# A change to a kernel

A Trainium2 kernel in raw Bass. Each change is traced through the code before it is run; then its result is given, and at the end why.

## The inputs

From the reference program:

~~~python
kernel_name = 'mk_sandwich_d1_jaxref_r8_4fcaf9'
~~~

The reference program's inputs, by name, type and shape:

~~~text
L0_attn_x: float32 [32, 256, 128]
L0_attn_in_proj_w: float32 [128, 512]
L0_attn_conv_w: float32 [256, 1, 3]
L0_attn_conv_b: float32 [256]
L0_attn_x_proj_w: float32 [256, 288]
L0_attn_dt_proj_w: float32 [256, 256]
L0_attn_dt_proj_b: float32 [256]
L0_attn_out_proj_w: float32 [256, 128]
L0_attn_A_log: float32 [256, 16]
L0_attn_D_param: float32 [256]
L0_ffn_gate_w: float32 [16, 128]
L0_ffn_Wg: float32 [16, 256, 128]
L0_ffn_Wu: float32 [16, 256, 128]
L0_ffn_Wd: float32 [16, 128, 256]
L0_ffn_Ws_g: float32 [256, 128]
L0_ffn_Ws_u: float32 [256, 128]
L0_ffn_Ws_d: float32 [128, 256]
~~~

## The kernel

This version passes the check below. Parts that the changes do not touch are left out, as marked.

~~~python
from contextlib import ExitStack
import numpy as np
import concourse.bass as bass
from concourse import mybir
F32 = mybir.dt.float32
BF16 = mybir.dt.bfloat16
ALU = mybir.AluOpType
ACT = mybir.ActivationFunctionType
AX = mybir.AxisListType
P = 128
EPS = 1e-5
LOG = "natural_log"
LOG_EXP = "natural_log_exp_and_others"
def build(nc, a, out):
    B, S, DM = a["x"].shape
    TOK = B * S
    TILES = TOK // P
    DI = a["w_z"].shape[1]
    H2 = DI // P
    NG = DI // 64
    NSP = 8
    PAIRS = B // 2
    N = 2 * S
    CH = N // P
    STEPS = H2 * 4
    ITEMS = 2 * STEPS
    SPI = 2
    x_v = a["x"].rearrange("b (c p) d -> p (b c) d", p=P)
    out_v = out.rearrange("b (c p) d -> p (b c) d", p=P)
    bc_rows = nc.dram_tensor("bc_rows", (2, 32, N), F32, kind="Internal").ap()
    with ExitStack() as top:
        def sb(name, shape, dt=F32, ctx=top):
            return ctx.enter_context(nc.sbuf_tensor(name, shape, dt))
        def sem(name, ctx=top):
            return ctx.enter_context(nc.semaphore(name))
        X = sb("X", [P, TILES, DM])
        ident = sb("ident", [P, P])
        stats = sb("stats", [P, TILES, 6])
        mv = sb("mv", [P, TILES, 2])
        lnv = sb("lnv", [P, TILES])
        rstd = sb("rstd", [P, TILES])
        eps = sb("eps", [P, 1])
        xhT = sb("xhT", [P, B, S + 2])
        O = xhT[:, :, 0:S].rearrange("p b (c d) -> p b c d", d=DM)
        x_back = [sem(f"x_back{i}") for i in range(2)]
        mamba(nc, a, X, xhT, O, ident, stats, mv, lnv, rstd, eps, x_v, bc_rows, x_back,
              dict(B=B, S=S, DM=DM, TILES=TILES, DI=DI, H2=H2, NG=NG, NSP=NSP, PAIRS=PAIRS, N=N,
                   CH=CH, STEPS=STEPS, ITEMS=ITEMS, SPI=SPI))
        experts(nc, a, X, O, xhT, ident, eps, out_v, x_back, dict(B=B, S=S, DM=DM, TILES=TILES))
def mamba(nc, a, X, xhT, O, ident, stats, mv, lnv, rstd, eps, x_v, bc_rows, x_back, k):
    B, S, DM, TILES, DI, H2, NG = (k[n] for n in ("B", "S", "DM", "TILES", "DI", "H2", "NG"))
# ... lines 52 to 58 stand in the diff
            return ctx.enter_context(nc.sbuf_tensor(name, shape, dt))
        def sem(name):
            return ctx.enter_context(nc.semaphore(name))
        w_z = sb("w_z", [P, DI])
        w_conv = sb("w_conv", [P, 3, DI])
        conv_b = sb("conv_b", [P, H2])
        w_delta = sb("w_delta", [P, 2, DI])
        w_bc = sb("w_bc", [P, 2, 32])
        dt_b = sb("dt_b", [P, H2])
        w_out = sb("w_out", [P, 2, DM])
        decay = sb("decay", [P, NG * NSP])
        dskip = sb("dskip", [P, H2])
        neg_ident = sb("neg_ident", [P, P])
        zeros = sb("zeros", [P, 2 * SPI, 1])
        skip_diag = sb("skip_diag", [P, H2, P])
        fold = sb("fold", [P, 64])
        uz = sb("uz", [P, 2, 4, N])
        dd = sb("dd", [P, 2, H2, N])
        delta, absx = dd[:, 0], dd[:, 1]
        relux = sb("relux", [P, H2, N])
        logx = sb("logx", [P, H2, N])
        dup = sb("dup", [P, 2, 2, H2, 2, N])
        bcf = sb("bcf", [32, N])
        b_dup = sb("b_dup", [P, 2, NSP, N])
        c_dup = X[:].rearrange("p (k t) d -> p k (t d)", k=2).rearrange("p k (s n) -> p k s n", s=NSP)
        states = sb("states", [P, RING, SPI, N])
        da = ctx.enter_context(nc.psum_tensor("da", [P, 3, SPI, N], F32))
        yp = ctx.enter_context(nc.psum_tensor("yp", [P, N], F32))
        mp = ctx.enter_context(nc.psum_tensor("mp", [P, N], F32))
        xh = dup[:, 1, 0].rearrange("p h g (c d) -> p (h g) c d", d=DM)
        w_xdT = dup[:, 1, 1, 0, 0, :].rearrange("p (k n) -> p k n", k=2)
        w_dt = dup[:, 1, 1, 0, 1, :].rearrange("p (k n) -> p k n", k=2)
        w_rest = dup[:, 1, 1, 1].rearrange("p g n -> p (g n)")
        w_u = w_rest[:, 0:DI]
# ... lines 93 to 95 left out
        QT, QP = TILES // 4, PAIRS // 4
# ... lines 97 to 102 left out
        id_zero = sem("id_zero")
        id_ready = sem("id_ready")
        pads_ready = sem("pads_ready")
        eps_ready = sem("eps_ready")
        exp_ready = sem("exp_ready")
        decay_ready = sem("decay_ready")
        wc_ready = sem("wc_ready")
        skip_ready = sem("skip_ready")
        wp_ready = sem("wp_ready")
        wd_ready = sem("wd_ready")
        stats_ready = sem("stats_ready")
        mv_ready = sem("mv_ready")
        ln_ready = sem("ln_ready")
        rstd_ready = sem("rstd_ready")
        xh_ready = sem("xh_ready")
        tp_ready = sem("tp_ready")
        tp_free = sem("tp_free")
        da_ready = sem("da_ready")
        dbu_ready = sem("dbu_ready")
        scan_done = sem("scan_done")
        hc_dve = sem("hc_dve")
        hc_pool = sem("hc_pool")
        sum_done = sem("sum_done")
        gate_done = sem("gate_done")
        mp_ready = sem("mp_ready")
        mp_free = sem("mp_free")
        silu_done = sem("silu_done")
        sp_exp = sem("sp_exp")
        sp_one = sem("sp_one")
        sp_log = sem("sp_log")
        sp_lost = sem("sp_lost")
        sp_sum = sem("sp_sum")
        zeros_set = sem("zeros_set")
        delta_ready = sem("delta_ready")
        du_ready = sem("du_ready")
        rows_out = [sem(f"rows_out{i}") for i in range(2)]
        b_in = [sem(f"b_in{i}") for i in range(2)]
# ... lines 140 to 146 stand in the diff
            if is_at(n, 0):
                return 9 + stage - (stage > OUT)
            if is_at(n, PAIRS - 1):
                return 8 * n + 6
            return 8 * n + 8 + stage
        def over_pairs(eng, body):
            body(0, 0, 0, True, False)
            with eng.Fori(0, (PAIRS - 4) // 2) as j:
                body(2 * j + 1, 1, j, False, False)
                body(2 * j + 2, 0, j + 1, False, False)
            for n in range(PAIRS - 3, PAIRS):
                body(n, n % 2, n // 2, False, n == PAIRS - 1)
        def item(i):
            return i // 8, SPI * (i % 8 // 2), i % 2
        ON_POOL = (1, 4, 7, 10, 13)
        POOL_C = len(ON_POOL)
        DVE_C = ITEMS - POOL_C
        BUFFER = (0, 1, 2, 0, 1, 2, 0, 2, 0, 2, 0, 1, 2, 0, 1, 2)
        SOFT, SOFT_FIRST, BEFORE_SOFT, AFTER_SOFT = 1, 2, 4, 11
        def on_pool(i):
            return i in ON_POOL
        def pool_c(n, i):
            return POOL_C * n + sum(j <= i for j in ON_POOL)
        def dve_c(n, i):
            return DVE_C * n + i + 1 - sum(j <= i for j in ON_POOL)
        def user_before(i):
            j = i - 1
            while BUFFER[j % ITEMS] != BUFFER[i]:
                j -= 1
            return j
        def soft(m):
            return da[:, SOFT_FIRST if is_at(m, 0) else SOFT]
# ... lines 179 to 185 stand in the diff
                if not (isinstance(no, int) and no == 0):
                    pe.wait_ge(mp_free, no)
                u = uz[:, 1 - par, 2:4, :]
                if stage in (CONV0, CONV1):
                    h = stage - CONV0
                    for tap in range(3):
                        last = nc.tensor.matmul(mp[:].rearrange("p (b t) -> p b t", b=2),
                                                w_conv[:, tap, h * P:(h + 1) * P],
                                                xhT[:, bass.ds(2 * m, 2), tap:tap + S], start=(tap == 0), stop=(tap == 2))
                elif stage in (Z0, Z1):
                    h = stage - Z0
                    last = nc.tensor.matmul(mp[:].rearrange("p (b t) -> p b t", b=2),
                                            w_z[:, h * P:(h + 1) * P],
                                            xhT[:, bass.ds(2 * m, 2), 1:S + 1], start=True, stop=True)
                elif stage in (DELTA0, DELTA1):
                    h = stage - DELTA0
                    pe.wait_ge(silu_done, m + 1)
                    for c in range(2):
                        last = nc.tensor.matmul(mp[:], w_delta[:, c, h * P:(h + 1) * P], u[:, c, :],
                                                start=(c == 0), stop=(c == 1))
                elif stage == BC:
                    for c in range(2):
                        last = nc.tensor.matmul(mp[0:32, :], w_bc[:, c, :], u[:, c, :], start=(c == 0), stop=(c == 1))
                last.then_inc(mp_ready, 1)
            def output(m, par, no):
                pe.wait_ge(mp_free, no)
                pe.wait_ge(gate_done, 2 * m + 2)
                for c in range(CH):
                    for h in range(H2):
                        last = nc.tensor.matmul(mp[:, c * DM:(c + 1) * DM], uz[:, par, h, c * P:(c + 1) * P],
                                                w_out[:, h, :], start=(h == 0), stop=(h == 1))
                last.then_inc(mp_ready, 1)
            def sums(m, par, step):
                h, q = step // 4, step % 4
                if q == 0:
                    if not (is_at(m, 0) and h == 0):
                        pe.wait_ge(gate_done, 2 * m + h)
                    nc.tensor.matmul(yp[:], skip_diag[:, h, :], uz[:, 1 - par, 2 + h, :], start=True, stop=False,
                                     skip_group_check=True)
                pe.wait_ge(hc_dve, dve_c(m, 2 * step + 1))
                if on_pool(2 * step) or on_pool(2 * step + 1):
                    pe.wait_ge(hc_pool, pool_c(m, 2 * step + 1))
                for s in range(SPI):
                    for i in range(2):
                        last = nc.tensor.matmul(yp[64 * i:64 * i + 64, :], fold[:], states[:, (2 * step + i) % RING, s, :],
                                                start=False, stop=(q == 3 and s == SPI - 1), skip_group_check=True)
                last.then_inc(sum_done, 1)
            def softplus(m):
                pe.wait_ge(sp_lost, m + 1)
                for h in range(H2):
                    nc.tensor.matmul(soft(m)[:, h, :], neg_ident[:], logx[:, h, :], start=False, stop=False,
                                     skip_group_check=True)
                    last = nc.tensor.matmul(soft(m)[:, h, :], neg_ident[:], relux[:, h, :], start=False, stop=True,
                                            skip_group_check=True)
                last.then_inc(sp_sum, 1)
            def turn(q):
                for n in range(QP * q, QP * q + QP):
                    pe.wait_ge(xh_ready, CH * (n + 1))
                    if n >= 4:
                        pe.wait_ge(tp_free, n - 3)
                    for c in range(CH):
                        last = nc.tensor.transpose(tp[:, n % 4, c * P:(c + 1) * P], xh[:, n % 4, c, :], ident[:])
                    last.then_inc(tp_ready, 1)
            pe.wait_ge(id_ready, 1)
            turn(0)
            pe.wait_ge(w_loaded, SMALL)
            pe.wait_ge(wc_ready, 1)
            pe.wait_ge(pads_ready, 2)
            pe.wait_ge(tp_free, 1)
            project(CONV0, 0, 0, before(CONV0))
            project(CONV1, 0, 0, before(CONV1))
            for c in range(2):
                for r in range(2):
                    last = nc.tensor.matmul(wp[:, c, 0:DI], w_xdT[:, r, c * P:(c + 1) * P], w_dt[:, r, :],
                                            start=(r == 0), stop=(r == 1))
            last.then_inc(wp_ready, 1)
            pe.wait_ge(wd_ready, 1)
            project(DELTA0, 0, 0, before(DELTA0))
            project(DELTA1, 0, 0, before(DELTA1))
            project(BC, 0, 0, before(BC))
            pe.wait_ge(skip_ready, H2 + 2)
            softplus(0)
            turn(1)
            project(Z0, 0, 0, before(Z0))
            turn(2)
            project(Z1, 0, 0, before(Z1))
            turn(3)
            for no, stage in enumerate((CONV0, CONV1)):
                project(stage, 1, 1, len(BEFORE) + no)
# ... lines 275 to 284 stand in the diff
                            output(n - 1, 1 - par, no)
                    elif s in (CONV0, CONV1):
                        if not is_at(n, PAIRS - 2, PAIRS - 1):
# ... lines 288 to 297 stand in the diff
        @block.scalar
        def _(act):
            def free(n, i):
                if on_pool(i):
                    act.wait_ge(scan_done, ITEMS * n + i + 1)
                else:
                    act.wait_ge(hc_dve, dve_c(n, i))
            def decays(n, par, uses, first, last, i):
                h, s0, g = item(i)
                factors = da[:, BUFFER[i]]
                if i in (0, 8):
                    act.wait_ge(dup_in[par][i // 8], 64 * uses + 64)
                j = user_before(i)
                if not (first and j < 0):
                    if i == AFTER_SOFT and not last:
                        act.wait_ge(du_ready, n + 2)
                    elif j >= 0:
                        free(n, j)
                    else:
                        free(n - 1, j + ITEMS)
                if (first and j < 0) or i == AFTER_SOFT or not on_pool(j % ITEMS):
                    nc.scalar.activation(first_columns(factors), zeros[:], ACT.Copy)
                src = dup[:, par, 0, h, g, :].rearrange("p (b t) -> p b t", b=2)
                for s in range(SPI):
                    col = (2 * h + g) * NSP + s0 + s
                    ins = nc.scalar.activation(factors[:, s, :].rearrange("p (b t) -> p b t", b=2)[:, :, 1:S], src[:, :, 1:S],
                                               ACT.Exp, scale=decay[:, col:col + 1])
                ins.then_inc(da_ready, 1)
            def evacuate(stage, m, par, no):
                act.wait_ge(mp_ready, no + 1)
                if stage in (CONV0, CONV1):
                    h = stage - CONV0
                    last = nc.scalar.activation(uz[:, 1 - par, 2 + h, :], mp[:], ACT.Identity, bias=conv_b[:, h:h + 1])
                elif stage in (Z0, Z1):
                    last = nc.scalar.activation(uz[:, par, stage - Z0, :], mp[:], ACT.Copy)
                elif stage in (DELTA0, DELTA1):
                    h = stage - DELTA0
                    nc.scalar.activation(absx[:, h, :], mp[:], ACT.Abs, bias=dt_b[:, h:h + 1])
                    last = nc.scalar.activation(relux[:, h, :], mp[:], ACT.Relu, bias=dt_b[:, h:h + 1])
                elif stage == OUT:
                    last = nc.scalar.activation(O[:, bass.ds(2 * m, 2)], mp[:].rearrange("p (b c d) -> p b c d", b=2, d=DM),
                                                ACT.Copy)
                last.then_inc(mp_free, 1)
# ... lines 341 to 343 left out
            def log(m):
                if not is_at(m, 0):
# ... lines 346 to 350 left out
            def softplus(m):
                act.wait_ge(sp_sum, m + 1)
                nc.scalar.activation(delta, soft(m), ACT.Copy, scale=-1.0).then_inc(delta_ready, 1)
            def parts(m, par, uses, no):
                act.wait_ge(mp_ready, no + 1)
                if not is_at(m, 0):
                    act.wait_ge(rows_out[1 - par], 16 * (uses + par))
# ... lines 358 to 370 left out
            act.dma_start(conv_rows, a["conv_w"].unsqueeze(0).broadcast_to([P, 3, DI])).then_inc(conv_loaded, 16)
# ... lines 372 to 377 left out
            evacuate(CONV0, 0, 0, before(CONV0))
            evacuate(CONV1, 0, 0, before(CONV1))
# ... lines 380 to 383 left out
            nc.scalar.preload_act_table_set(LOG_EXP)
            inverse(1, QT, TILES)
            evacuate(DELTA0, 0, 0, before(DELTA0))
            evacuate(DELTA1, 0, 0, before(DELTA1))
            negative_exp(0, before(DELTA1))
            log(0)
            parts(0, 0, 0, before(BC))
            softplus(0)
            turned(1)
            evacuate(Z0, 0, 0, before(Z0))
            turned(2)
            evacuate(Z1, 0, 0, before(Z1))
            turned(3)
            evacuate(CONV0, 1, 1, len(BEFORE))
            act.wait_ge(tp_free, PAIRS)
            act.wait_ge(decay_ready, 2)
            act.wait_ge(zeros_set, 1)
            def body(n, par, uses, first, last):
                nxt = uses + par if not isinstance(n, int) else (n + 1) // 2
                for s in range(STEPS):
                    for i in (2 * s, 2 * s + 1):
                        decays(n, par, uses, first, last, i)
                        if i == 6 and not last:
                            log(n + 1)
                    no = place(n, s - 1)
                    if s == 0:
                        if last:
                            act.wait_ge(mp_free, 8 * n + 6)
                            nc.scalar.activation(uz[:, par, 0:2, :], uz[:, par, 0:2, :], ACT.Silu).then_inc(silu_done, 1)
                        else:
                            evacuate(CONV1, n + 1, 1 - par, 8 if first else 8 * n + 7)
                            act.wait_ge(mp_free, 9 if first else 8 * n + 8)
                            nc.scalar.activation(uz[:, par, :, :], uz[:, par, :, :], ACT.Silu).then_inc(silu_done, 1)
                        nc.scalar.preload_act_table_set(LOG_EXP)
# ... lines 418 to 430 stand in the diff
                            act.wait_ge(dup_in[par][1], 64 * uses + 64)
                        evacuate(s - 1, n + 1, 1 - par, no)
                        if s == DELTA1 + 1:
                            negative_exp(n + 1, no)
            over_pairs(act, body)
            evacuate(OUT, PAIRS - 1, (PAIRS - 1) % 2, 8 * (PAIRS - 1) + 7)
            act.wait_ge(mp_free, 8 * (PAIRS - 1) + 8)
        @block.gpsimd
# ... lines 439 to 446 stand in the diff
            nc.gpsimd.memset(ident[:], 0.0).then_inc(id_zero, 1)
            pool.wait_ge(id_zero, 1)
            nc.gpsimd.affine_select(out=ident[:], in_=ident[:], compare_op=ALU.not_equal, fill=1.0,
                                    base=0, pattern=[[-1, P]], channel_multiplier=1).then_inc(id_ready, 1)
            nc.gpsimd.memset(xhT[:, :, 0:1], 0.0).then_inc(pads_ready, 1)
            nc.gpsimd.memset(xhT[:, :, SP1 - 1:SP1], 0.0).then_inc(pads_ready, 1)
            nc.gpsimd.memset(zeros[:], 0.0).then_inc(zeros_set, 1)
            def body(n, par, uses, first, last):
                for i in range(ITEMS):
                    h, s0, g = item(i)
                    if i in (0, 8):
                        pool.wait_ge(dup_in[par][h], 64 * uses + 64)
                    if i == 0:
                        pool.wait_ge(b_in[par], 32 * uses + 32)
                    if i % 2 == 0 and not (first and i < RING):
                        pool.wait_ge(sum_done, STEPS * n + (i - RING) // 2 + 1)
                    nc.gpsimd.tensor_tensor(states[:, i % RING], b_dup[:, par, s0:s0 + SPI, :],
                                            dup[:, par, 1, h, g, :].unsqueeze(1).broadcast_to([P, SPI, N]),
                                            ALU.mult).then_inc(dbu_ready, 1)
                    if on_pool((i - LAG) % ITEMS):
                        if i >= LAG:
                            times_c(n, par, uses, i - LAG)
                        elif not first:
                            times_c(n - 1, 1 - par, 0, i - LAG + ITEMS)
            over_pairs(pool, body)
            for i in ON_POOL:
                if i >= ITEMS - LAG:
                    times_c(PAIRS - 1, (PAIRS - 1) % 2, 0, i)
        @block.vector
        def _(dve):
            def times_c(n, par, i):
                s0 = item(i)[1]
                dve.wait_ge(scan_done, ITEMS * n + i + 1)
                nc.vector.tensor_tensor(states[:, i % RING], da[:, BUFFER[i]], c_dup[:, par, s0:s0 + SPI, :], ALU.mult
# ... lines 481 to 488 left out
            def gate(n, par, h):
                dve.wait_ge(sum_done, STEPS * n + 4 * h + 4)
# ... lines 491 to 506 left out
                                                ALU.subtract, ALU.mult).then_inc(xh_ready, 1)
            nc.vector.memset(eps[:], EPS).then_inc(eps_ready, 1)
            dve.wait_ge(x_in[0], 16)
            statistics(0, QT)
            dve.wait_ge(w_loaded, SMALL)
            nc.vector.tensor_scalar(decay[:], decay[:], 60.0, None, ALU.min).then_inc(decay_ready, 1)
            dve.wait_ge(conv_loaded, 16)
            nc.vector.tensor_tensor(w_conv[:], conv_rows, w_u.unsqueeze(1).broadcast_to([P, 3, DI]), ALU.mult
                                    ).then_inc(wc_ready, 1)
            dve.wait_ge(id_ready, 1)
            for h in range(H2):
                nc.vector.tensor_scalar(skip_diag[:, h, :], ident[:], dskip[:, h:h + 1], None, ALU.mult).then_inc(skip_ready, 1)
            nc.vector.tensor_scalar(neg_ident[:], ident[:], -1.0, None, ALU.mult).then_inc(skip_ready, 1)
            nc.vector.tensor_tensor(fold[:], ident[:, 0:64], ident[:, 64:P], ALU.add).then_inc(skip_ready, 1)
            dve.wait_ge(rstd_ready, 1)
            norm(0)
            dve.wait_ge(exp_ready, 1)
            nc.vector.tensor_scalar(decay[:], decay[:], -1.0, None, ALU.mult).then_inc(decay_ready, 1)
            for i in range(1, 4):
                dve.wait_ge(x_in[i], 16)
                statistics(i * QT, (i + 1) * QT)
            dve.wait_ge(rstd_ready, 2)
            norm(1)
            lost(0)
            inputs(0, 0)
            norm(2)
            norm(3)
            def body(n, par, uses, first, last):
                for i in range(ITEMS):
                    ring, factors = states[:, i % RING], da[:, BUFFER[i]]
                    dve.wait_ge(da_ready, ITEMS * n + i + 1)
                    dve.wait_ge(dbu_ready, ITEMS * n + i + 1)
                    to = ring if on_pool(i) else factors
                    nc.vector.tensor_tensor_scan(to.rearrange("p s t -> p (s t)"), factors.rearrange("p s t -> p (s t)"),
                                                 ring.rearrange("p s t -> p (s t)"),
# ... lines 542 to 549 stand in the diff
                        gate(n - 1, 1 - par, 1)
                    if i == 6 and not last:
                        lost(n + 1)
                    if i == 9 and not last:
                        inputs(n + 1, 1 - par)
                    if i == 11:
                        gate(n, par, 0)
            over_pairs(dve, body)
            times_c(PAIRS - 1, (PAIRS - 1) % 2, ITEMS - 1)
            gate(PAIRS - 1, (PAIRS - 1) % 2, 1)
            dve.wait_ge(gate_done, 2 * PAIRS)
        @block.sync
# ... lines 562 to 570 stand in the diff
                        for sh in range(2):
# ... lines 572 to 585 stand in the diff
                    sp.wait_ge(xh_ready, TILES // 2 * (m + 1))
# ... lines 587 to 593 stand in the diff
                    sp.wait_ge(w_loaded, SMALL)
                sp.dma_start(X[:, i * QT:(i + 1) * QT, :], x_v[:, i * QT:(i + 1) * QT, :]).then_inc(x_in[i], 16)
            spread(0, 0, 0)
            spread(1, 1, 0)
            with sp.Fori(0, (PAIRS - 2) // 2) as j:
                spread(2 * j + 2, 0, j + 1)
                spread(2 * j + 3, 1, j + 1)
# ... lines 601 to 607 stand in the diff
                sp.wait_ge(hc_pool, POOL_C * (PAIRS - 1 + i))
                sp.dma_start(X[:, half, :], x_v[:, half, :]).then_inc(x_back[i], 16)
def experts(nc, a, X, O, xhT, ident, eps, out_v, x_back, k):
    B, S, DM, TILES = (k[n] for n in ("B", "S", "DM", "TILES"))
    E, F = a["wgT"].shape[1:]
    CAP = int(S * 2.0 / E)
    FH = F // P
    PAIRS, N, CH = B // 2, 2 * S, 2 * S // P
    GB = P // E
    GROUPS = B // GB
    SLOTS = E * CAP
    EG = SLOTS // P
    Y = O
    with ExitStack() as ctx:
        def sb(name, shape, dt=F32, c=ctx):
            return c.enter_context(nc.sbuf_tensor(name, shape, dt))
        def ps(name, shape, c):
            return c.enter_context(nc.psum_tensor(name, shape, F32))
        def sems(c, *names):
            return [c.enter_context(nc.semaphore(n)) for n in names]
        mvf = sb("mvf", [P, TILES, 2])
        rstdf = sb("rstdf", [P, TILES])
        gate_wT = sb("gate_wT", [P, E])
        wsgT = sb("wsgT", [P, F])
        wsuT = sb("wsuT", [P, F])
        wsdT = sb("wsdT", [P, FH, DM])
        mask_e = sb("mask_e", [P, E])
        mask_b = sb("mask_b", [P, GB])
        pick_b = sb("pick_b", [P, GB, P], BF16)
        row_t = sb("row_t", [P, S])
        col_t = sb("col_t", [P, 2])
        idx_x = sb("idx_x", [P, GROUPS, SLOTS], BF16)
        slot_i = sb("slot_i", [P, EG, GROUPS, GB])
        slot_w = sb("slot_w", [P, EG, GROUPS, GB])
        def normed(dve, dst, t):
            return nc.vector.tensor_scalar(dst, X[:, bass.ds(t, 1), :], mvf[:, bass.ds(t, 1), 0], rstdf[:, bass.ds(t, 1)],
                                           ALU.subtract, ALU.mult)
        with ExitStack() as c:
            G4 = 4
            GP, GT = PAIRS // G4, TILES // G4
# ... lines 648 to 655 left out
            hT = sb("hT", [P, GP, N], c=c)
            gl = sb("gl", [P, FH, N], c=c)
            hs = sb("hs", [P, FH, N], c=c)
            tp, lp, yp = ps("tp3", [P, N], c), ps("lp3", [P, N], c), ps("yp3", [P, N], c)
            gp, up = ps("gp", [P, FH, N], c), ps("up", [P, FH, N], c)
# ... lines 661 to 671 left out
            me = mask_e[:].unsqueeze(2).broadcast_to([P, E, CAP])
# ... lines 673 to 686 left out
                with eng.Fori(0, G4 - 2) as j:
                    body(j + 1)
            LAST = range(PAIRS - GP, PAIRS)
            @block.sync
            def _(sp):
                for tile, name in ((gate_wT, "gate_wT"), (wsgT, "wsgT"), (wsuT, "wsuT"), (wsdT, "wsdT")):
                    sp.dma_start(tile[:], a[name]).then_inc(wf_loaded, 16)
            @block.gpsimd
            def _(pool):
                nc.gpsimd.memset(mask_e[:], 0.0).then_inc(ones_set, 1)
                nc.gpsimd.memset(mask_b[:], 1.0).then_inc(ones_set, 1)
                nc.gpsimd.iota(i_t[:], pattern=[[1, S]], base=0, channel_multiplier=0).then_inc(iota_ready, 1)
                nc.gpsimd.iota(i_p[:], pattern=[[P, 2]], base=0, channel_multiplier=1).then_inc(iota_ready, 1)
                pool.wait_ge(ones_set, 2)
                nc.gpsimd.affine_select(out=mask_b[:], in_=mask_b[:], compare_op=ALU.is_ge, fill=0.0, base=0,
                                        pattern=[[-E, GB]], channel_multiplier=1).then_inc(masks_ready, 1)
                pool.wait_ge(masks_ready, 1)
                nc.gpsimd.affine_select(out=mask_b[:], in_=mask_b[:], compare_op=ALU.is_ge, fill=0.0, base=E - 1,
                                        pattern=[[E, GB]], channel_multiplier=-1).then_inc(masks_ready, 1)
                for n in range(GB):
                    if n:
                        pool.wait_ge(masks_ready, n + 2)
                    nc.gpsimd.affine_select(out=mask_e[:], in_=mask_e[:], compare_op=ALU.not_equal, fill=1.0,
                                            base=-E * n, pattern=[[-1, E]], channel_multiplier=1).then_inc(masks_ready, 1)
                for half in range(2):
                    pool.wait_ge(x_back[half], 16)
                    with pool.Fori(half * PAIRS // 2, (half + 1) * PAIRS // 2) as n:
                        pool.wait_ge(on_ready, CH * n + CH)
                        gx = X[:, bass.ds(CH * n, CH), :].rearrange("p (b c) d -> p b c d", c=2)
                        nc.gpsimd.tensor_tensor(gx, gx, O[:, bass.ds(2 * n, 2)], ALU.add).then_inc(x_ready, 1)
                for g in range(GROUPS):
                    pool.wait_ge(found, GROUPS * (CAP // 8 - 1) + g + 1)
                    nc.gpsimd.tensor_tensor(w_x[:, g].rearrange("p (e c) -> p e c", e=E), me,
                                            best[:, g].unsqueeze(1).broadcast_to([P, E, CAP]), ALU.mult).then_inc(w_expanded, 1)
# ... lines 721 to 726 stand in the diff
                    act.wait_ge(l_ready, g + 1)
                    nc.scalar.activation(r[:, bass.ds(g * GT, GT)], lno[:, l, bass.ds(g * GT, GT)], ACT.Exp,
                                         scale=-0.5).then_inc(r_ready, 1)
                def inverse_o(g):
                    inverse(g, mvo, rstdo, 0, mo_ready, lo_ready, ro_ready)
                def inverse_x(g):
                    inverse(g, mvf, rstdf, 1, mx_ready, lx_ready, rx_ready)
                def turned(n, i):
                    act.wait_ge(tp_ready, n + 1)
                    if not is_at(n, 0, 1, 2, 3):
                        act.wait_ge(up_ready, FH * (n - 3))
                    nc.scalar.activation(hT[:, i, :], tp[:], ACT.Copy).then_inc(hT_ready, 1)
                def gelus(n):
                    for h in range(FH):
                        act.wait_ge(gp_ready, FH * n + h + 1)
                        if not is_at(n, 0):
                            act.wait_ge(hs_ready, FH * (n - 1) + h + 1)
                        nc.scalar.activation(gl[:, h], gp[:, h], ACT.Gelu).then_inc(gl_ready, 1)
                def evacuate(n):
                    act.wait_ge(yp_ready, n + 1)
                    nc.scalar.activation(Y[:, bass.ds(2 * n, 2)], yp[:].rearrange("p (b c d) -> p b c d", b=2, d=DM),
                                         ACT.Copy).then_inc(yp_free, 1)
                def body(g):
                    for i in range(GP):
                        n = GP * g + i
                        gelus(n)
                        if i == 1:
                            inverse_o(g + 1)
                        if i < 3:
                            turned(n + 1, i + 1)
                            evacuate(n)
                        else:
                            inverse_x(g + 1)
                            evacuate(n)
# ... lines 761 to 774 left out
                act.wait_ge(yp_free, PAIRS)
            @block.vector
            def _(dve):
# ... lines 778 to 802 left out
                def norm(n, par):
                    if not is_at(n, 0, 1):
# ... lines 805 to 812 left out
                def products(n):
                    if not is_at(n, 0):
# ... lines 815 to 819 left out
                def body(g):
                    for i in range(GP):
# ... lines 822 to 828 left out
                        elif i == 1:
                            norm_o(g + 1)
                        elif i == 2:
# ... lines 832 to 842 left out
                nc.vector.tensor_copy(pick_b[:], mask_b[:].unsqueeze(2).broadcast_to([P, GB, P])).then_inc(copied, 1)
# ... lines 844 to 854 left out
                dve.wait_ge(lp_free, PAIRS)
# ... lines 856 to 858 left out
                nc.vector.tensor_tensor(L[:], L[:], top[:].unsqueeze(2).broadcast_to(wide), ALU.subtract).then_inc(soft, 1)
# ... lines 860 to 867 left out
                for h in range(2):
                    nc.vector.tensor_tensor(scores[:, h], lv[:, h], dv[:, h].unsqueeze(2).broadcast_to([P, B, E]),
# ... lines 870 to 889 left out
                for g in range(GROUPS):
                    nc.vector.tensor_tensor(idx_x[:, g].rearrange("p (e c) -> p e c", e=E), me,
                                            best_f[:, g].unsqueeze(1).broadcast_to([P, E, CAP]), ALU.mult).then_inc(expanded, 1)
# ... lines 893 to 898 left out
            def _(pe):
                def turn(n, par):
                    pe.wait_ge(xf_ready, n + 1)
                    if not is_at(n, 0):
# ... lines 903 to 906 left out
                def logits(n, k):
                    pe.wait_ge(hT_ready, n + 1)
                    if not is_at(n, 0):
# ... lines 910 to 914 left out
                def gate_up(n, k):
                    for h in range(FH):
                        if not is_at(n, 0):
# ... lines 918 to 923 left out
                def down(n):
                    pe.wait_ge(hs_ready, FH * n + FH)
                    if not is_at(n, 0):
# ... lines 927 to 972 left out
        def load_weights(sp, n, par):
            for tile, name in zip(weights, ("wgT", "wuT", "wdT")):
                sp.dma_start(tile[:, par], a[name][:, bass.ds(n, 1)]).then_inc(w_in[par], 16)
# ... lines 976 to 980 left out
def by_two(eng, count, body, tail=1):
    body(0, 0)
    with eng.Fori(0, (count - tail) // 2) as j:
        body(2 * j + 1, 1)
        body(2 * j + 2, 0)
    for n in range(count - tail, count):
        body(n, n % 2)
def is_at(n, *values):
    return isinstance(n, int) and n in values
def gather(nc, XG, normed, idx_x, pick_b, col_t, load_weights, k):
    E, B, CAP = XG.shape[1:]
    SLOTS, GB, DM = E * CAP, pick_b.shape[1], k["DM"]
    with ExitStack() as c:
# ... lines 994 to 1007 left out
        def _(sp):
            load_weights(sp, 0, 0)
            load_weights(sp, 1, 1)
        @block.tensor
        def _(pe):
            def indices(n, par, g, b):
                if not is_at(n, 0, 1):
# ... lines 1015 to 1017 left out
            def take(n, par):
                if not is_at(n, 0, 1):
# ... lines 1020 to 1043 left out
        def _(act):
            def index_copy(n, par):
                act.wait_ge(ip_ready, n + 1)
                if not is_at(n, 0, 1):
# ... lines 1048 to 1052 left out
            def middle(n, par):
                act.wait_ge(rest_ready, n + 1)
                if not is_at(n, 0, 1):
                    act.wait_ge(xp_ready, n - 1)
                nc.scalar.activation(x_lo[:, par:par + 1, 0], xt[:, bass.ds(n, 1)], ACT.Copy).then_inc(mid_ready, 1)
            def body(n, par):
                if not is_at(n, B - 2, B - 1):
                    index_copy(n + 2, par)
                    middle(n + 2, par)
                if not is_at(n, B - 4, B - 3, B - 2, B - 1):
# ... lines 1063 to 1075 left out
        def _(dve):
# ... lines 1077 to 1079 left out
            def body(n, par):
                dve.wait_ge(ib_ready, n + 1)
                if not is_at(n, 0, 1):
# ... lines 1083 to 1086 left out
                if not is_at(n, B - 4, B - 3, B - 2, B - 1):
# ... lines 1088 to 1092 left out
        def _(pool):
# ... lines 1094 to 1100 left out
            def body(n, par):
                if not is_at(n, B - 2, B - 1):
                    low(n + 2, par)
                if not is_at(n, B - 4, B - 3, B - 2, B - 1):
# ... lines 1105 to 1112 left out
def run_experts(nc, XG, XO, first_out, weights, w_in, load_weights):
    E, B, CAP = XG.shape[1:]
# ... lines 1115 to 1118 left out
    DM = wd.shape[3]
    BT = P // CAP
    EP = P // CAP
    with ExitStack() as c:
# ... lines 1123 to 1132 left out
        def _(sp):
            with sp.Fori(0, E // 2 - 1) as j:
                for par in range(2):
                    n = 2 * j + 2 + par
                    sp.wait_ge(dp_ready, 2 * n - 2)
                    load_weights(sp, n, par)
        @block.tensor
        def _(pe):
            def up_gate(n, par, chunk):
                k = 2 * n + chunk
                for h in range(FH):
                    if not is_at(k, 0):
# ... lines 1145 to 1148 left out
            def down(n, par, chunk):
                k = 2 * n + chunk
                pe.wait_ge(hx_ready, FH * k + FH)
                if not is_at(k, 0, 1):
# ... lines 1153 to 1158 left out
            def expert(n, par, uses, last=False):
                up_gate(n, par, 1)
                down(n, par, 0)
                if not last:
                    pe.wait_ge(w_in[1 - par], 48 * uses + 48)
# ... lines 1164 to 1171 left out
            expert(E - 1, 1, 0, last=True)
        @block.scalar
        def _(act):
            def gelus(k):
                for h in range(FH):
                    act.wait_ge(gp_ready, FH * k + h + 1)
                    if not is_at(k, 0):
                        act.wait_ge(hx_ready, FH * (k - 1) + h + 1)
                    nc.scalar.activation(gl[:, h], gp[:, h], ACT.Gelu).then_inc(gl_ready, 1)
            def put_away(n, e, chunk, dst):
                act.wait_ge(dp_ready, 2 * n + chunk + 1)
                for b in range(BT):
                    to = dst[CAP * e:CAP * e + CAP, :, CB * chunk:CB * chunk + CB, :].rearrange(
# ... lines 1185 to 1187 left out
            def group(g, dst):
                for e in range(EP):
                    n = EP * g + e
                    gelus(2 * n + 1)
                    put_away(n, e, 0, dst)
                    if not is_at(n, E - 1):
                        gelus(2 * n + 2)
                    put_away(n, e, 1, dst)
# ... lines 1196 to 1202 left out
        def _(dve):
            def body(k, par):
                for h in range(FH):
                    dve.wait_ge(gl_ready, FH * k + h + 1)
                    dve.wait_ge(up_ready, FH * k + h + 1)
                    if not is_at(k, 0, 1):
# ... lines 1209 to 1212 left out
def scatter(nc, X, Y, made, row_t, slot_i, slot_w, eps, out_v, k):
    S, DM, TILES = k["S"], k["DM"], k["TILES"]
    B, EG = k["B"], len(made)
# ... lines 1216 to 1221 left out
    with ExitStack() as c:
# ... lines 1223 to 1229 left out
        yp = c.enter_context(nc.psum_tensor("yss", [P, 2, 512], F32))
# ... lines 1231 to 1236 left out
        def _(pe):
            def body(n, par):
                pe.wait_ge(put_dve, n + 1)
                pe.wait_ge(put_act, n + 1)
                if not is_at(n, 0, 1):
# ... lines 1242 to 1249 left out
        def _(act):
            def places(n, par):
# ... lines 1252 to 1254 left out
                if not is_at(n, 0, 1):
# ... lines 1256 to 1261 left out
            nc.scalar.preload_act_table_set(LOG)
# ... lines 1263 to 1278 left out
        def _(dve):
            def places(n, par):
                if not is_at(n, 0, 1):
# ... lines 1282 to 1286 left out
            def body(n, par):
# ... lines 1288 to 1291 left out
                if not is_at(n, B - 1, B - 2):
# ... lines 1293 to 1334 left out
        def _(sp):
            with sp.Fori(0, G4) as g:
                sp.wait_ge(x_dve, g + 1)
                sp.wait_ge(x_pool, g + 1)
                tiles = bass.ds(2 * GB * g, 2 * GB)
                sp.dma_start(out_v[:, tiles, :], X[:, tiles, :]).then_inc(stored, 16)
            sp.wait_ge(stored, 16 * G4)
# ... lines 1342 to 1355 left out
def lay_out(inputs):
    i = {n.removeprefix("L0_"): np.asarray(v) for n, v in inputs.items()}
    DI, E, F, D = i["attn_out_proj_w"].shape[0], *i["ffn_Wg"].shape
    def rows(w):
# ... lines 1360 to 1362 left out
    return {
# ... lines 1364 to 1368 left out
        "w_xdT": rows(wx[:, 0:DI].T),
        "w_dt": rows(i["attn_dt_proj_w"]),
        "w_bc": rows(bc),
        "dt_b": np.ascontiguousarray(i["attn_dt_proj_b"].reshape(-1, P).T),
        "w_out": rows(i["attn_out_proj_w"]),
# ... lines 1374 to 1383 left out
~~~

## The check

Each version is built for the chip and then run in the instruction-level simulator with its race detector on. The run must end, and the outputs must be finite and agree with the reference within bounds. A version can fail by a data race, a semaphore race, a deadlock, NaN or inf, wrong values, a read of memory that it has not written, or a refusal by the build. The simulator fills memory that was never written with NaN and refuses most reads of bytes that still belong to an earlier tile. The race detector takes semaphore waits and drains, with what follows from them, as order. Queue order serves between TensorE's matmuls and transposes, except in the row-tile case below; on another engine it does not order a compute instruction's write after an earlier compute instruction's read, whatever the distance. It also counts as data races, when nothing orders them, two engines on one PSUM bank and 32-partition quadrant, reads included; two matmuls from different row tiles of one tiling mode into one bank and quadrant; and two Pool instructions in which different Q7 cores both read or both write the same 16 partitions, the cores being counted from each operand's start partition. A wait on an engine's compute instruction covers its earlier compute instructions. Most reads of SBUF or PSUM bytes last written under another tensor's name are refused, padding included.

## Change 1, to the kernel above

~~~diff
--- before.py
+++ after.py
@@ -52,7 +52,7 @@
     NSP, PAIRS, N, CH, STEPS, ITEMS, SPI = (
         k[n] for n in ("NSP", "PAIRS", "N", "CH", "STEPS", "ITEMS", "SPI"))
     RING = 8
-    LAG = 4
+    LAG = 2
     SP1 = S + 2
     with ExitStack() as ctx:
         def sb(name, shape, dt=F32):
@@ -140,7 +140,7 @@
         c_in = [sem(f"c_in{i}") for i in range(2)]
         dup_in = [[sem(f"dup_in{i}{h}") for h in range(H2)] for i in range(2)]
         block = ctx.enter_context(nc.Block())
-        DELTA0, DELTA1, OUT, BC, Z0, Z1, CONV0, CONV1 = range(8)
+        DELTA0, DELTA1, BC, OUT, Z0, Z1, CONV0, CONV1 = range(8)
         BEFORE = (CONV0, CONV1, DELTA0, DELTA1, BC, Z0, Z1)
         before = BEFORE.index
         def place(n, stage):
@@ -179,7 +179,7 @@
         def first_columns(v):
             return v.rearrange("p h (b t) -> p (h b) t", b=2)[:, :, 0:1]
         def rows_count(m):
-            return before(BC) + 1 if is_at(m, 0) else 8 * m + 4
+            return before(BC) + 1 if is_at(m, 0) else place(0, BC) + 1 if is_at(m, 1) else 8 * m + BC + 1
         @block.tensor
         def _(pe):
             def project(stage, m, par, no):
@@ -275,10 +275,8 @@
             pe.wait_ge(tp_free, PAIRS)
             def body(n, par, uses, first, last):
                 for s in range(STEPS):
-                    if s == 0 and not first:
-                        sums(n - 1, 1 - par, STEPS - 1)
-                    if s in (1, 2):
-                        sums(n, par, s - 1)
+                    if s == 3 and not last:
+                        softplus(n + 1)
                     no = place(n, s)
                     if s == OUT:
                         if not first:
@@ -288,10 +286,10 @@
                             project(s, n + 2, par, no)
                     elif not last:
                         project(s, n + 1, 1 - par, no)
-                    if s > 2:
+                    if s:
                         sums(n, par, s - 1)
-                    if s == 3 and not last:
-                        softplus(n + 1)
+                    elif not first:
+                        sums(n - 1, 1 - par, STEPS - 1)
             over_pairs(pe, body)
             sums(PAIRS - 1, (PAIRS - 1) % 2, STEPS - 1)
             output(PAIRS - 1, (PAIRS - 1) % 2, 8 * (PAIRS - 1) + 7)
@@ -418,13 +416,14 @@
                     elif s == OUT + 1:
                         if not first:
                             evacuate(OUT, n - 1, 1 - par, no)
+                        if not last:
+                            softplus(n + 1)
                     elif s == CONV0 + 1:
                         if not is_at(n, PAIRS - 2, PAIRS - 1):
                             evacuate(CONV0, n + 2, par, no)
                     elif last:
                         pass
                     elif s == BC + 1:
-                        softplus(n + 1)
                         parts(n + 1, 1 - par, nxt, no)
                     else:
                         if s == DELTA0 + 1:
@@ -439,8 +438,8 @@
         def _(pool):
             def times_c(n, par, uses, i):
                 s0 = item(i)[1]
-                if i == ON_POOL[0]:
-                    pool.wait_ge(c_in[par], 32 * uses + 32)
+                if i in (1, 4):
+                    pool.wait_ge(c_in[par], 64 * uses + (32 if i == 1 else 64))
                 pool.wait_ge(scan_done, ITEMS * n + i + 1)
                 nc.gpsimd.tensor_tensor(states[:, i % RING], states[:, i % RING], c_dup[:, par, s0:s0 + SPI, :], ALU.mult
                                         ).then_inc(hc_pool, 1)
@@ -542,8 +541,8 @@
                                                  0.0, ALU.mult, ALU.add).then_inc(scan_done, 1)
                     if i == 0 and not first:
                         times_c(n - 1, 1 - par, ITEMS - 1)
-                    if i == 1:
-                        dve.wait_ge(c_in[par], 32 * uses + 32)
+                    if i in (1, 5):
+                        dve.wait_ge(c_in[par], 64 * uses + (32 if i == 1 else 64))
                     if i and not on_pool(i - 1):
                         times_c(n, par, i - 1)
                     if i == 3 and not first:
@@ -562,9 +561,11 @@
         def _(sp):
             def spread(m, par, uses):
                 rows = bc_rows[par].rearrange("(k s) n -> k s n", k=4)
-                def broadcast(dst, first, arrived):
+                def broadcast(dst, first, states, arrived):
+                    count = states.stop - states.start
                     for sh in range(2):
-                        sp.dma_start(dst[64 * sh:64 * sh + 64], rows[first + sh].unsqueeze(0).broadcast_to([64, NSP, N])
+                        sp.dma_start(dst[64 * sh:64 * sh + 64, states],
+                                     rows[first + sh, states].unsqueeze(0).broadcast_to([64, count, N])
                                      ).then_inc(arrived, 16)
                 def channels(h):
                     for g in range(2):
@@ -572,14 +573,12 @@
                             sp.dma_start(dup[64 * sh:64 * sh + 64, par, :, h, g, :],
                                          dd[64 * g:64 * g + 64, :, h]).then_inc(dup_in[par][h], 16)
                 if not is_at(m, 0, 1):
-                    sp.wait_ge(b_in[par], 32 * uses)
-                    sp.wait_ge(c_in[par], 32 * uses)
                     sp.wait_ge(dbu_ready, ITEMS * m - ITEMS)
                     sp.wait_ge(da_ready, ITEMS * m - ITEMS)
                 sp.wait_ge(mp_free, rows_count(m))
                 sp.dma_start(bc_rows[par], bcf[:]).then_inc(rows_out[par], 16)
                 sp.wait_ge(rows_out[par], 16 * uses + 16)
-                broadcast(b_dup[:, par], 2, b_in[par])
+                broadcast(b_dup[:, par], 2, slice(0, NSP), b_in[par])
                 sp.wait_ge(du_ready, m + 1)
                 channels(0)
                 if is_at(m, 0, 1):
@@ -587,7 +586,8 @@
                 else:
                     sp.wait_ge(hc_pool, POOL_C * (m - 1))
                     sp.wait_ge(hc_dve, DVE_C * m - DVE_C)
-                broadcast(c_dup[:, par], 0, c_in[par])
+                for half in range(2):
+                    broadcast(c_dup[:, par], 0, slice(half * NSP // 2, (half + 1) * NSP // 2), c_in[par])
                 channels(1)
             for i in range(4):
                 if i == 1:
@@ -601,7 +601,7 @@
             for i in range(2):
                 sp.wait_ge(rows_out[i], 16 * PAIRS // 2)
                 sp.wait_ge(b_in[i], 32 * PAIRS // 2)
-                sp.wait_ge(c_in[i], 32 * PAIRS // 2)
+                sp.wait_ge(c_in[i], 64 * PAIRS // 2)
             for i in range(2):
                 half = slice(i * TILES // 2, (i + 1) * TILES // 2)
                 sp.wait_ge(hc_dve, DVE_C * (PAIRS - 1 + i))
@@ -721,6 +721,7 @@
             @block.scalar
             def _(act):
                 def inverse(g, mvt, r, l, ready, l_ready, r_ready):
+                    nc.scalar.preload_act_table_set(LOG_EXP)
                     act.wait_ge(ready, 2 * g + 2)
                     nc.scalar.activation(lno[:, l, bass.ds(g * GT, GT)], mvt[:, bass.ds(g * GT, GT), 1], ACT.Ln,
                                          scale=1.0 / P, bias=eps[:, 0:1]).then_inc(l_ready, 1)
~~~

### Trace

1. The hunks, in order.
 - `LAG` goes from 4 to 2: the Pool multiply by C comes two items after its product.
 - Stage numbers: BC becomes 2 and OUT 3. This touches `place`, and `mp` with `mp_ready`/`mp_free`.
 - `rows_count` gets a case for m = 1 and `8 * m + BC + 1` otherwise.
 - PE: softplus moves before the step-3 projection, and all `sums` now stand after the projections (`mp`, `yp`, `da`).
 - ACT: softplus moves from `BC + 1` to `OUT + 1`.
 - Pool and DVE: the `c_in` waits become two per pair, at 64*uses+32 and 64*uses+64.
 - SP: `broadcast` takes a range of states, two `b_in`/`c_in` waits go, and C is sent in two halves. The end wait becomes 64.
 - Experts: an activation table preload is added in `inverse`.

2. Does `LAG` = 2 block Pool? At i=3 Pool issues dbu(3), then `times_c` of item 1, which waits scan_done 16n+2. The scan of item 1 needs dbu(1), already issued, and da(1). Item 13 is multiplied at i=15, inside the same pair. Product 8 reuses slot 0 after sum_done 8n+1, which needs items 0 and 1; item 1 was multiplied at i=3. No cycle appears, and the tail loop `i >= ITEMS - LAG` is empty because 13 < 14, consistent with i=15.

3. Do the stage numbers agree? For n=0, `9 + stage - (stage > OUT)` gives DELTA0 9, DELTA1 10, BC 11, Z0 12, Z1 13, CONV0 14, CONV1 15. ACT's literal 8 is CONV1(1); its wait for 9 follows that. For n=1, `8n+8+stage` starts at 16. `rows_count(1)` = 11+1 = 12. For m=2, BC is produced in body 1 at 16+2 = 18, and 8*2+3 = 19 = 18+1. At n=PAIRS-2 the last projection is Z1 at 8n+13 = 8(n+1)+5, and OUT of the last body is 8(PAIRS-1)+6. The counts are consecutive.

4. Does the PE order deadlock with ACT? PE at s=0 projects DELTA0 after silu_done n+2, which ACT gives at its s=0 after items 0 and 1. Item 0 needs scan 13 of the earlier pair, and item 1 needs hc_dve for item 14, issued by DVE at its i=15. That DVE position needs dbu(15), whose sum_done wait is for step 3. None of these needs the deferred `sums(n - 1, ..., 7)`. At s=1 `sums(n, 0)` waits for gate(n-1, 1) at DVE i=3, whose items 2 and 3 come from ACT step 1; of PE, ACT's step 0 and 1 evacuations need only projections already issued.

5. Does softplus have its inputs at the new places? PE at s=3 waits `sp_lost`, which DVE gives at i=6 after ACT's log behind item 6. ACT does that in step 3 before `parts`, whose BC projection PE issued at s=2. ACT then does items 8 and 9 and `softplus` at s=4. PE before s=4 also issues OUT, which needs gate(n-1, 1) from DVE i=3. DVE `inputs` at i=9 precedes item 11, which ACT starts only after du_ready. The order closes. At the first pair OUT is skipped but softplus(1) is still issued on both sides.

6. Are the removed SP waits on `b_in` and `c_in` needed to protect the earlier use? For m ≥ 2, `dbu_ready` ≥ 16(m-1) covers the Pool products of pair m-2. Those came after Pool's wait for b_in 32*uses at that parity, so B's semaphore is settled. For C, `hc_dve` ≥ 11(m-1) and `hc_pool` ≥ 5(m-1) cover pair m-2, behind the wait for the full 64. The rewriting of `c_dup` and the counts of earlier uses are therefore ordered.

7. Which states does each C wait promise? `item(i)` gives s0 = 0, 0, 2, 2 for items 0..3 and 4, 4, 6, 6 for items 4..7. Half 0 is states 0..3, half 1 is 4..7. Pool item 1 wants half 0 and item 4 half 1. DVE waits 32 at i=1 and 64 at i=5, before multiplying item 5 at i=6. The intended mapping is right if count 32 means half 0.

8. Does count 32 mean half 0? The writer is `for half in range(2): broadcast(c_dup[:, par], 0, slice(...), c_in[par])`. Each `broadcast` issues two DMAs with `.then_inc(arrived, 16)`, so four DMAs go out on SP. No wait stands between the second and the third. For m=0, par=0, all four may be in flight with c_in[0] rising from 0 to 64. The DVE line is `dve.wait_ge(c_in[par], 64 * uses + (32 if i == 1 else 64))`, hence 32 at i=1.

9. Could queue order on SP settle it? The Trainium skill, on DMA, states that completion is not FIFO per issuing engine. It also says that each participating engine posts its own +1, so that two in-flight DMAs sharing a semaphore let a threshold pass before the earlier one has fully landed. Thus 32 can be made of 16 from sh=0 of half 0 plus 16 from the third DMA, or of partial counts of all four. Different increments can meet the wait. The old code waited for 32 when only two DMAs, all of them needed, were in flight; the new one waits for a middle value.

10. Is the intermediate wait harmless because of some other order? Multiplying item 0 reads `c_dup[:, par, 0:2, :]`. DVE's other waits are da_ready, dbu_ready and scan_done. da_ready for items 0..3 follows `dup_in[par][0]`, and channels(0) is issued before the C halves, so it orders nothing about C. `dup_in[par][1]` is waited on by ACT only for item 8 or at its s=1. None of these covers the C DMAs. Pool's wait at item 1 has the same hole.

11. Remaining places. The end waits of 64 * PAIRS // 2 match 64 per use. The destination and source of a half are both [64, 4, N]. The preload in `inverse` names the set holding Ln and Exp, used by both activations there.

12. Weighing: counts, stage order and cycles close. The c_in wait at 64*uses+32 is met by increments of any of four unordered DMAs on one semaphore, on every schedule from the first pair on. The resulting unordered read of `c_dup` is a data race that follows from this wait. The forecast is a report of the semaphore wait first.

Verdict before the run: it fails with a semaphore race (chance of passing: 13 in 100).

### Result

The version failed with a semaphore race.

~~~text
SemaphoreRace: Pool (I-1656) waits for semaphore $147 c_in0 >= 32, which can be met by SP (I-2880) (incremented it to 16), SP (I-2881) (incremented it to 32) and also by SP (I-2882) (incremented it to 48), SP (I-2883) (incremented it to 64): on hardware the wait may pass after either.
~~~

## Trying a fix

Steps 8 and 9 found it: Pool's wait for c_in0 >= 32 can count I-2880 and I-2881, half 0, or I-2882 and I-2883, half 1. DVE's wait at i=1 has the same slip. Each half needs its own semaphore, counting 32 per use, without serializing SP.

~~~diff
--- before.py
+++ after.py
@@ -138,5 +138,5 @@
         rows_out = [sem(f"rows_out{i}") for i in range(2)]
         b_in = [sem(f"b_in{i}") for i in range(2)]
-        c_in = [sem(f"c_in{i}") for i in range(2)]
+        c_in = [[sem(f"c_in{i}{half}") for half in range(2)] for i in range(2)]
         dup_in = [[sem(f"dup_in{i}{h}") for h in range(H2)] for i in range(2)]
         block = ctx.enter_context(nc.Block())
@@ -440,5 +440,5 @@
                 s0 = item(i)[1]
                 if i in (1, 4):
-                    pool.wait_ge(c_in[par], 64 * uses + (32 if i == 1 else 64))
+                    pool.wait_ge(c_in[par][i // 4], 32 * uses + 32)
                 pool.wait_ge(scan_done, ITEMS * n + i + 1)
                 nc.gpsimd.tensor_tensor(states[:, i % RING], states[:, i % RING], c_dup[:, par, s0:s0 + SPI, :], ALU.mult
@@ -543,5 +543,5 @@
                         times_c(n - 1, 1 - par, ITEMS - 1)
                     if i in (1, 5):
-                        dve.wait_ge(c_in[par], 64 * uses + (32 if i == 1 else 64))
+                        dve.wait_ge(c_in[par][i // 5], 32 * uses + 32)
                     if i and not on_pool(i - 1):
                         times_c(n, par, i - 1)
@@ -588,5 +588,5 @@
                     sp.wait_ge(hc_dve, DVE_C * m - DVE_C)
                 for half in range(2):
-                    broadcast(c_dup[:, par], 0, slice(half * NSP // 2, (half + 1) * NSP // 2), c_in[par])
+                    broadcast(c_dup[:, par], 0, slice(half * NSP // 2, (half + 1) * NSP // 2), c_in[par][half])
                 channels(1)
             for i in range(4):
@@ -602,5 +602,6 @@
                 sp.wait_ge(rows_out[i], 16 * PAIRS // 2)
                 sp.wait_ge(b_in[i], 32 * PAIRS // 2)
-                sp.wait_ge(c_in[i], 64 * PAIRS // 2)
+                for half in range(2):
+                    sp.wait_ge(c_in[i][half], 32 * PAIRS // 2)
             for i in range(2):
                 half = slice(i * TILES // 2, (i + 1) * TILES // 2)
~~~

Each wait now needs both DMAs of its half. Before the next use of a parity, SP waits for `hc_dve` and `hc_pool` counts that follow both consumers' waits, so later increments are ordered. `dbu_ready` also covers Pool's waits before `bc_rows` is rewritten. Two more semaphores are allocated, with ample room likely. A hidden fault in the stage order or in left-out lines remains the main risk. Chance of passing: 86 in 100.

The patched version passed the check.

The run confirms the split semaphores in the simulator; the patched version was not run on a chip. The patch cures the fault: each wait asks for all 32 that the two DMAs of its half supply per use. SP gains no wait between the halves, and the early start on half 0 stays. DVE's wait at i=1 is mended along with Pool's. No hunk was tested alone, and the count of free semaphores was assumed.

## Why change 1 failed

The Trainium skill's DMA page decides it: completion is not FIFO per issuing engine, and DMAs in flight on one semaphore can together reach a threshold before the earlier one has landed. Before the change, 32 was the full count of the only two C DMAs of a use, so any order of landing was safe.

On a trn2 chip the result could be wrong: Pool or DVE could multiply by C states 0 to 3 before they land.

The trace in hindsight. The forecast before the run was right, and steps 8 and 9 decided it. The message confirms it for Pool; the DVE wait has the same form, but the message does not name it.

Step 12's data race is a consequence of the same wait, not a second fault; the patched version passes without it. That pass also bears out, in the simulator, what steps 2 to 6 concluded about `LAG`, the stage numbers, the softplus order and the removed SP waits. Steps 4 to 6 rested partly on left-out lines, such as the increments behind `gate_done`, `sp_lost` and `du_ready`.

To carry over. When several DMAs increment one semaphore, as when a transfer is split and readers start on its first part, check that every increment which a wait does not count is ordered after the wait or after the increments that it counts; otherwise the awaited value does not say which part has landed.
